# A change to a kernel

A Trainium2 kernel in Tile. Each change is traced through the code before it is run; then its result is given, and at the end why.

## The inputs

From the reference program:

~~~python
kernel_name = 'mk_prb_d4_jaxref_r8_529f4b'
~~~

The reference program's inputs, by name, type and shape:

~~~text
L0_attn_x: float32 [2, 1024, 128]
L0_attn_Wq: float32 [8, 128, 128]
L0_attn_bq: float32 [8, 128]
L0_attn_Wk: float32 [8, 128, 128]
L0_attn_bk: float32 [8, 128]
L0_attn_Wv: float32 [8, 128, 128]
L0_attn_bv: float32 [8, 128]
L0_attn_Wo: float32 [8, 128, 128]
L0_attn_bo: float32 [8, 128]
L0_attn_ln1_s: float32 [8, 128]
L0_attn_ln1_b: float32 [8, 128]
L0_attn_Wf1: float32 [8, 128, 512]
L0_attn_bf1: float32 [8, 512]
L0_attn_Wf2: float32 [8, 512, 128]
L0_attn_bf2: float32 [8, 128]
L0_attn_ln2_s: float32 [8, 128]
L0_attn_ln2_b: float32 [8, 128]
L0_ffn_in_proj_w: float32 [384, 128]
L0_ffn_in_proj_b: float32 [384]
L0_ffn_out_proj_w: float32 [128, 128]
L0_ffn_out_proj_b: float32 [128]
L0_ffn_ln1_g: float32 [128]
L0_ffn_ln1_b: float32 [128]
L0_ffn_ln2_g: float32 [128]
L0_ffn_ln2_b: float32 [128]
L0_ffn_w_group: float32 [128, 4]
L0_ffn_b_group: float32 [4]
L0_ffn_w_expert: float32 [4, 128, 2]
L0_ffn_b_expert: float32 [4, 2]
L0_ffn_w1: float32 [8, 128, 256]
L0_ffn_b1: float32 [8, 256]
L0_ffn_w2: float32 [8, 256, 128]
L0_ffn_b2: float32 [8, 128]
L1_attn_Wq: float32 [128, 128]
L1_attn_Wk: float32 [128, 128]
L1_attn_Wv: float32 [128, 128]
L1_attn_Wf: float32 [128, 256]
L1_attn_g_norm_w: float32 [32]
L1_attn_Wo: float32 [128, 128]
L1_ffn_gate_w: float32 [8, 128]
L1_ffn_W1: float32 [8, 128, 128]
L1_ffn_b1: float32 [8, 128]
L1_ffn_W2: float32 [8, 128, 128]
L1_ffn_b2: float32 [8, 128]
L2_attn_W_in: float32 [128, 512]
L2_attn_conv_w: float32 [256, 1, 4]
L2_attn_conv_b: float32 [256]
L2_attn_W_x: float32 [256, 33]
L2_attn_W_dt: float32 [1, 256]
L2_attn_b_dt: float32 [256]
L2_attn_A_log: float32 [256, 16]
L2_attn_D_param: float32 [256]
L2_attn_W_out: float32 [256, 128]
L2_ffn_gate_w: float32 [14, 128]
L2_ffn_w1: float32 [14, 128, 256]
L2_ffn_b1: float32 [14, 256]
L2_ffn_w2: float32 [14, 256, 128]
L2_ffn_b2: float32 [14, 128]
L3_attn_Wq: float32 [128, 128]
L3_attn_bq: float32 [128]
L3_attn_Wk: float32 [128, 128]
L3_attn_bk: float32 [128]
L3_attn_Wv: float32 [128, 128]
L3_attn_bv: float32 [128]
L3_attn_Wo: float32 [128, 128]
L3_attn_bo: float32 [128]
L3_ffn_w_gate: float32 [352, 128]
L3_ffn_w_up: float32 [352, 128]
L3_ffn_w_down: float32 [128, 352]
~~~

## The kernel

This version passes the check below. Parts that the changes do not touch are left out, as marked.

~~~python
import math
from contextlib import ExitStack, nullcontext
import concourse.bass as bass
import concourse.tile as tile
from concourse import mybir
from concourse._compat import with_exitstack
from concourse.masks import make_identity
F32 = mybir.dt.float32
BF16 = mybir.dt.bfloat16
I32 = mybir.dt.int32
AF = mybir.ActivationFunctionType
ALU = mybir.AluOpType
AX = mybir.AxisListType
PSUM = bass.MemoryType.PSUM
P = 128
B = 2
S = 1024
T = B * S
D = 128
NT = T // P
NTB = S // P
CH = 512
# ... lines 23 to 30 left out
L2_DI, L2_DS, L2_DC = 256, 16, 4
# ... lines 32 to 37 left out
def mm(c, out, lhsT, rhs, start=True, stop=True):
    c.nc.tensor.matmul(out, lhsT, rhs, start=start, stop=stop)
# ... lines 40 to 44 left out
def tt(c, out, a, b, op):
    c.nc.vector.tensor_tensor(out, a, b, op)
# ... lines 47 to 54 left out
    c.ident = cp.tile([P, P], F32, tag="ident", name="ident")
# ... lines 56 to 107 left out
    c.cols = {}
    loaded = []
    for n, rows in enumerate((rows1, rows2)):
# ... lines 111 to 113 left out
        at = 0
# ... lines 115 to 126 left out
        for n, (rt, rows, total) in enumerate(loaded):
            pt = ps.tile([P, total], F32, tag="mm", name=f"rows_ps{n}")
# ... lines 129 to 136 left out
def layernorm(c, sb, ps, r, out, n, eps, g=None, b=None, tag="ln", tags=("ln_sq", "ln_fac"), ptag="mm"):
    nc = c.nc
    xc = ps.tile([P, n], F32, tag=ptag, name=f"{tag}_xc")
# ... lines 140 to 146 left out
    nc.scalar.activation(fac, fac, AF.Exp, scale=-0.5)
# ... lines 148 to 152 left out
def layernorm_all(c, x, out, eps, name):
    tc = c.tc
    with tc.tile_pool(name=f"{name}_sb", bufs=2) as sb, tc.tile_pool(name=f"{name}_ps", bufs=3, space=PSUM) as ps:
        for b in range(B):
            layernorm(c, sb, ps, x[:, b * S : (b + 1) * S], out[:, b * S : (b + 1) * S], S, eps, tag=f"{name}{b}")
def transpose_cols(c, ps, out, rows, name, tag="tr"):
    E = rows.shape[2]
    for q in range(NT // 4):
        pt = ps.tile([E, CH], F32, tag=tag, name=f"{name}_t{q}")
# ... lines 162 to 164 left out
def softmax_last(c, sb, x, name):
    nc = c.nc
    _, A, E = x.shape
# ... lines 168 to 175 left out
def first_max(c, sb, x, name):
    nc = c.nc
    _, A, E = x.shape
# ... lines 179 to 183 left out
    first = sb.tile([P, A], F32, tag=f"{name}_f", name=f"{name}_f")
# ... lines 185 to 192 left out
def top_two(c, sb, p, name):
    _, A, E = p.shape
    m1, oh1 = first_max(c, sb, p, f"{name}_1")
    rest = sb.tile([P, A, E], F32, tag=f"{name}_rest", name=f"{name}_rest")
    c.nc.vector.scalar_tensor_tensor(rest, oh1, -4.0, p, ALU.mult, ALU.add)
    m2, oh2 = first_max(c, sb, rest, f"{name}_2")
# ... lines 199 to 201 left out
    E, nf = w1.shape[0], F // P
    for e in range(E):
        w1t = sb.tile([P, F], F32, tag="w1", name=f"{name}_w1_{e}", bufs=4)
        nc.sync.dma_start(w1t, w1[e])
        w2t = sb.tile([P, nf, D], F32, tag="w2", name=f"{name}_w2_{e}", bufs=4)
# ... lines 207 to 220 left out
def split3(c, wk, x, out, name, bufs=2, rtag="split_r", p=P):
# ... lines 222 to 224 left out
    rest = wk.tile([p, n], F32, tag=rtag, name=f"{name}_r", bufs=bufs)
# ... lines 226 to 228 left out
def l0_mha(c, w, xT, xnT, r, again=False):
    nc, tc = c.nc, c.tc
    HG, HD, NP, NR = 4, 8, 3, 75
    NG = L0_NHEAD // HG
    HT = NTB // 2
    LEAD = 24
    scale = 1.0 / math.sqrt(D // L0_NHEAD)
    with ExitStack() as es:
        wp = es.enter_context(tc.tile_pool(name="mha_w", bufs=1))
        wk = es.enter_context(tc.tile_pool(name="mha_wk", bufs=2))
        dp = es.enter_context(tc.tile_pool(name="mha_d", bufs=1, space=bass.MemoryType.DRAM))
        ps = es.enter_context(tc.tile_pool(name="mha_ps", bufs=3, space=PSUM))
# ... lines 241 to 248 left out
            pt = ps.tile([P, CH], F32, tag="mm", name=f"pt{q}")
# ... lines 250 to 284 left out
            pt = ps.tile([P, 3, D], F32, tag="mm", name="pt_w")
# ... lines 286 to 295 left out
            xc = ps.tile([P, CH], F32, tag="mm", name=f"n0_xc{tag}")
# ... lines 297 to 302 left out
            var = ps.tile([P, CH], F32, tag="mm", name=f"n0_var{tag}")
# ... lines 304 to 312 left out
                pq = ps.tile([P, CH], F32, tag="mm", name=f"pq{b}_{o}_{a}")
# ... lines 314 to 320 left out
                x3 = wk.tile([P, NP, CH], BF16, tag="x3", name=f"x3{b}_{o}_{a}", bufs=4)
# ... lines 322 to 334 left out
            pv = ps.tile([P, 4, D], F32, tag="mm", name=f"pv{b}_{g}")
# ... lines 336 to 351 left out
            pt2 = ps.tile([P, NG, D], F32, tag="mm", name="pt_wo")
# ... lines 353 to 387 left out
            sc = ps.tile([P, S], F32, tag="mm", name=f"sc{m}")
# ... lines 389 to 399 left out
            pm = ps.tile([NP * HG, CH], BF16, tag="mm", name=f"pm{s}_{h}")
# ... lines 401 to 414 left out
        def finish(b, h, osb, step):
            tag = f"{b}_{h}"
            cs = slice(h * CH, (h + 1) * CH)
            sums = ps.tile([16, CH], F32, tag="mm", name=f"sums{tag}")
# ... lines 419 to 429 left out
                    rb = ps.tile([P, 2, CH], F32, tag="mm", name=f"rb{tag}_{g}")
# ... lines 431 to 434 left out
            def project():
                po = ps.tile([P, CH], F32, tag="mm", name=f"po{tag}")
                for g in range(NG):
                    mm(c, po, woT[:, g, :], osb[:, g, cs], g == 0, g == NG - 1)
                at = slice(b * S + h * CH, b * S + (h + 1) * CH)
                nc.vector.scalar_tensor_tensor(r[:, at], po, c.cols["m_ob"], xnT[:, at], ALU.add, ALU.add)
# ... lines 441 to 458 left out
        with tc.manual_schedule(engines={mybir.EngineType.PE}):
# ... lines 460 to 471 left out
            for m in range(LEAD + n_max):
# ... lines 473 to 475 left out
                if n >= 0:
# ... lines 477 to 480 left out
                    cs = slice(h * CH, (h + 1) * CH)
# ... lines 482 to 485 left out
                    st = ps.tile([P, 2 * CH], F32, tag="mm", name=f"st{n}")
# ... lines 487 to 542 left out
    c.slots = {}
    for name, cap in MOE_CAP.items():
        n = (MOE_E[name] * cap + P) // P
        c.slots[name] = {}
# ... lines 547 to 553 left out
def token_rows(c, sb, ps, xT, name):
    nc = c.nc
    rows = sb.tile([P, NT, D], F32, tag="rows", name=f"{name}_rows")
    for q in range(NT // 4):
        pt = ps.tile([P, CH], F32, tag="q", name=f"{name}_pr{q}")
# ... lines 559 to 563 left out
def places(c, sb, ps, ohs, cap, name, all_or_none):
    nc = c.nc
    K, E = len(ohs), ohs[0].shape[2]
    used = ohs[0]
    if K > 1:
        used = sb.tile([P, NT, E], F32, tag="used", name=f"{name}_used")
        tt(c, used, ohs[0], ohs[1], ALU.add)
    uf = used.rearrange("p t e -> p (t e)")
    pr = ps.tile([P, 2, CH // 2], F32, tag="q", name=f"{name}_rank")
    mm(c, pr[:, 0, : NT * E], c.not_before, uf)
    mm(c, pr[:, 1, : NT * E], c.ones, uf)
    less, tot = (pr[:, n, : NT * E].rearrange("p (t e) -> p e t", e=E) for n in range(2))
# ... lines 576 to 586 left out
    if all_or_none:
# ... lines 588 to 590 left out
    else:
        mask = sb.tile([P, E, NT], F32, tag="sums", name=f"{name}_mask")
        nc.vector.tensor_scalar(mask, incl, cap - 0.5, None, ALU.is_lt)
    nc.vector.scalar_tensor_tensor(incl, bcast_last(c.iota[:, :E], NT), float(cap), incl, ALU.mult, ALU.add)
    spare = sb.tile([P, 1], F32, tag="spare", name=f"{name}_spare")
    nc.vector.tensor_scalar(spare, c.row_of, float(E * cap), None, ALU.add)
    nc.vector.scalar_tensor_tensor(incl, incl, spare, mask, ALU.subtract, ALU.mult)
    nc.vector.tensor_scalar(incl, incl, spare, None, ALU.add)
    pos = sb.tile([P, K, NT], F32, tag="pos", name=f"{name}_pos")
    for k, oh in enumerate(ohs):
        pick = sb.tile([P, NT, E], F32, tag="pick", name=f"{name}_pick{k}")
        tt(c, pick, oh, incl.rearrange("p e t -> p t e"), ALU.mult)
        nc.vector.tensor_reduce(pos[:, k, :], pick, AX.X, ALU.add)
# ... lines 604 to 610 stand in the diff
    R = cap // P
    xs, ys = c.slots[name]["x"], c.slots[name]["y"]
    rows = token_rows(c, sb, ps, xT, name)
    pos, count, keep = places(c, sb, ps, ohs, cap, name, all_or_none)
    if all_or_none:
        for k, oh in enumerate(ohs):
            tt(c, oh, oh, bcast_mid(keep, NT), ALU.mult)
            kept = sb.tile([P, NT], F32, tag="kept", name=f"{name}_kept{k}")
            nc.vector.tensor_reduce(kept, oh, AX.X, ALU.add)
            tt(c, gates[k], gates[k], kept, ALU.mult)
    else:
        over = sb.tile([P, 1], F32, tag="over", name=f"{name}_over")
        nc.vector.tensor_reduce(over, count, AX.X, ALU.max)
        n = int(name[1])
        nc.vector.tensor_scalar(c.bad[:, n : n + 1], over, cap + 0.5, None, ALU.is_gt)
    yield
    for t in range(NT):
        for k in range(K):
# ... lines 629 to 655 stand in the diff
            for f in range(nf):
# ... lines 657 to 681 stand in the diff
    combT = sb.tile([E, T], F32, tag="combT", name=f"{name}_combT")
    b2t = sb.tile([E, D], F32, tag="b2", name=f"{name}_b2d")
    nc.sync.dma_start(b2t, b2)
    for oh, g in zip(ohs, gates):
        tt(c, oh, oh, bcast_last(g, E), ALU.mult)
    if len(ohs) > 1:
        tt(c, ohs[0], ohs[0], ohs[1], ALU.add)
    if keep is not None:
        tt(c, ohs[0], ohs[0], bcast_mid(keep, NT), ALU.mult)
    transpose_cols(c, ps, combT, ohs[0], name, tag="q")
    with tc.tile_pool(name=f"{name}_acc", bufs=1, space=PSUM) as pa, tc.tile_pool(name=f"{name}_pd", bufs=1, space=PSUM) as pd:
        acc = [pa.tile([P, CH], F32, tag=f"acc{ch}", name=f"{name}_acc{ch}") for ch in range(NCH)]
        for ch in range(NCH):
            mm(c, acc[ch], b2t, combT[:, ch * CH : (ch + 1) * CH], True, False)
        experts(c, sb, pd, acc, xT, w1, w2, b1, combT, F, func, name, out_chunk)
def l0_attn(c, w, xnT, xT):
    nc, tc = c.nc, c.tc
    with tc.tile_pool(name="a0_w", bufs=2) as wp, tc.tile_pool(name="a0", bufs=2) as sb, tc.tile_pool(
        name="a0_y", bufs=1
    ) as yp, tc.tile_pool(name="a0_ps", bufs=3, space=PSUM) as ps:
        y = [xnT[:, b * S : (b + 1) * S] for b in range(B)]
        NF = L0_F // P
        for l in range(L0_LAYERS):
# ... lines 705 to 711 left out
            def col(key, l=l):
                return c.cols[key][:, l : l + 1]
            def elu1(pq, bias, out, ksum, tag):
                e = sb.tile([P, S], F32, tag="e", name=f"a0_e{tag}")
                nc.scalar.activation(e, pq, AF.Exp, bias=bias)
# ... lines 717 to 719 left out
            Q, woc, ob = [None] * B, [None] * B, [None] * B
            lns = [None] * B
            for b in range(B):
                tag = f"{l}_{b}"
                pk = ps.tile([P, S], F32, tag="mm", name=f"a0_pk{tag}")
                mm_wide(c, pk, wqkvo[:, 1, :], y[b])
                K = sb.tile([P, S], F32, tag="K", name=f"a0_K{tag}")
                ksum = sb.tile([P, 1], F32, tag="ksum", name=f"a0_ksum{tag}")
                elu1(pk, col("bk"), K, ksum, f"k{tag}")
                pv = ps.tile([P, S], F32, tag="mm", name=f"a0_pv{tag}")
# ... lines 730 to 732 left out
                pq = ps.tile([P, S], F32, tag="mm", name=f"a0_pq{tag}")
# ... lines 734 to 744 left out
                pb = ps.tile([P, 1], F32, tag="mm", name=f"a0_pb{tag}")
# ... lines 746 to 748 left out
            yield
            for b in range(B):
                nc.scalar.activation(Q[b], Q[b], AF.Ln, scale=lns[b], bias=c.tiny)
            r = [None] * B
            for b in range(B):
                nc.scalar.activation(Q[b], Q[b], AF.Tanh, scale=0.5)
                pa = ps.tile([P, S], F32, tag="mm", name=f"a0_pa{l}_{b}")
                mm_wide(c, pa, woc[b], Q[b])
                r[b] = sb.tile([P, S], F32, tag="r", name=f"a0_r{l}_{b}")
                nc.scalar.activation(r[b], pa, AF.Gelu_apprx_tanh, bias=ob[b])
                tt(c, r[b], r[b], y[b], ALU.add)
            yield
            x1 = [None] * B
            for b in range(B):
                x1[b] = sb.tile([P, S], F32, tag="x1", name=f"a0_x1{l}_{b}")
                layernorm(c, sb, ps, r[b], x1[b], S, 1e-6, col("ln1_s"), col("ln1_b"), tag=f"a0_n1{l}_{b}")
            for b in range(B):
                yield
                h = sb.tile([P, NF, S], F32, tag="h", name=f"a0_h{l}_{b}")
                for f in range(NF):
                    ph = ps.tile([P, S], F32, tag="mm", name=f"a0_ph{l}_{b}_{f}")
                    mm_wide(c, ph, wf1[:, f * P : (f + 1) * P], x1[b])
                    nc.scalar.activation(
                        h[:, f, :], ph, AF.Gelu_apprx_tanh, bias=c.cols["bf1"][:, 4 * l + f : 4 * l + f + 1]
                    )
                pf = ps.tile([P, S], F32, tag="mm", name=f"a0_pf{l}_{b}")
                for f in range(NF):
                    mm_wide(c, pf, wf2[:, f, :], h[:, f, :], f == 0, f == NF - 1)
                r[b] = sb.tile([P, S], F32, tag="r", name=f"a0_r2{l}_{b}")
                nc.scalar.activation(r[b], pf, AF.Gelu_apprx_tanh, bias=col("bf2"))
                tt(c, r[b], r[b], x1[b], ALU.add)
            for b in range(B):
                y[b] = yp.tile([P, S], F32, tag=f"y{b}", name=f"a0_y{l}_{b}")
                layernorm(c, sb, ps, r[b], y[b], S, 1e-6, col("ln2_s"), col("ln2_b"), tag=f"a0_n2{l}_{b}")
# ... lines 783 to 791 stand in the diff
def l0_experts(c, w, sb, ps, x, x1, r, general):
    nc, cols = c.nc, c.cols
    for ch in range(NCH):
        cs = slice(ch * CH, (ch + 1) * CH)
        layernorm(c, sb, ps, r[:, cs], x1[:, cs], CH, 1e-5, cols["m_ln1_g"], cols["m_ln1_b"], tag=f"n0a{ch}", ptag="q")
        yield
    ohs, gates = l0_route(c, w, sb, ps, x1)
    yield
    def out_chunk(ch, acc):
        cs = slice(ch * CH, (ch + 1) * CH)
        tt(c, r[:, cs], x1[:, cs], acc, ALU.add)
    args = (w["L0_ffn_w1"], w["L0_ffn_w2"], cols["l0_b1"], w["L0_ffn_b2"], L0_EF, AF.Relu)
    if general:
        dense_moe(c, sb, "m0", x1, ohs, gates, None, *args, ps, out_chunk)
    else:
        yield from moe_sparse(c, sb, ps, "m0", x1, ohs, gates, *args, out_chunk)
    for ch in range(NCH):
        cs = slice(ch * CH, (ch + 1) * CH)
        layernorm(c, sb, ps, r[:, cs], x1[:, cs], CH, 1e-5, cols["m_ln2_g"], cols["m_ln2_b"], tag=f"n0b{ch}", ptag="q")
        tt(c, x[:, cs], x[:, cs], x1[:, cs], ALU.add)
        yield
def layer0(c, w, xT, xnT, general=False):
    tc = c.tc
    with tc.tile_pool(name="l0", bufs=1) as sb:
        r = sb.tile([P, T], F32, tag="r0", name="l0_r")
        l0_mha(c, w, xT, xnT, r, general)
        with tc.tile_pool(name="e0", bufs=1) as s2, tc.tile_pool(name="e0_ps", bufs=2, space=PSUM) as ps:
            x1 = s2.tile([P, T], F32, tag="x1", name="l0_x1")
            moe = l0_experts(c, w, s2, ps, xT, x1, r, general)
            if general:
                for _ in moe:
                    pass
            else:
                in_turn(l0_attn(c, w, xnT, xT), moe)
        if general:
            for _ in l0_attn(c, w, xnT, xT):
                pass
def l1_gsa_scan(c, w, xnT, oT):
    nc, tc = c.nc, c.tc
    HP = L1_H // 2
    with ExitStack() as es:
        wp = es.enter_context(tc.tile_pool(name="g_w", bufs=1))
        sb = es.enter_context(tc.tile_pool(name="g_sb", bufs=1))
        wk = es.enter_context(tc.tile_pool(name="g_wk", bufs=2))
        ps = es.enter_context(tc.tile_pool(name="g_ps", bufs=2, space=PSUM))
        pa = es.enter_context(tc.tile_pool(name="g_pa", bufs=1, space=PSUM))
# ... lines 838 to 857 left out
        for b in range(B):
# ... lines 859 to 879 left out
            po = pa.tile([P, S], F32, tag="po", name=f"l1_po{b}")
            for hp in range(HP):
# ... lines 882 to 887 left out
                for k in range(L1_K):
# ... lines 889 to 895 left out
                    pr = wk.tile([P, S], F32, tag="pr", name=f"l1_pr{tag}")
# ... lines 897 to 910 left out
                for v in range(L1_K):
# ... lines 912 to 917 left out
                    pr = wk.tile([P, S], F32, tag="pr", name=f"l1_pr2{tag}")
# ... lines 919 to 938 left out
def l1_gsa(c, w, xnT, oT):
# ... lines 940 to 942 left out
    with ExitStack() as es:
        wp = es.enter_context(tc.tile_pool(name="g_w", bufs=1))
        sb = es.enter_context(tc.tile_pool(name="g_sb", bufs=1))
        wk = es.enter_context(tc.tile_pool(name="g_wk", bufs=2))
# ... lines 947 to 961 left out
        first = wp.tile([P, S], F32, tag="first", name="first")
# ... lines 963 to 977 left out
        for n in range(4):
            qds.append(wp.tile([P, L1_H, P], F32, tag=f"qd{n}", name=f"l1_qd{n}"))
            nc.gpsimd.memset(qds[n], 0.0)
        with tc.tile_pool(name="g_ps0", bufs=3, space=PSUM) as ps:
            for b in range(B):
# ... lines 983 to 986 left out
                    pq = ps.tile([P, S], F32, tag="mm", name=f"l1_pq{b}_{n}")
# ... lines 988 to 991 left out
                for g in range(2):
                    gs = slice(4 * g, 4 * g + 4)
                    pk = ps.tile([P, 4, 2, D], F32, tag="mm", name=f"l1_pk{b}_{g}")
# ... lines 995 to 997 left out
                    nc.scalar.activation(kt[b][:, gs, :], pk[:, :, 0, :], AF.Silu)
                    nc.vector.tensor_copy(vt[b][:, gs, :], pk[:, :, 1, :])
                yield
            for b in range(B):
                xb = xnT[:, b * S : (b + 1) * S]
                ef.append(sb.tile([P, 2, S], F32, tag=f"ef{b}", name=f"l1_ef{b}"))
                sf.append(sb.tile([P, 2, S], F32, tag=f"sf{b}", name=f"l1_sf{b}"))
                for a in range(2):
                    pz = ps.tile([P, S], F32, tag="mm", name=f"l1_pz{b}_{a}")
                    mm_wide(c, pz, wf[:, a * P : (a + 1) * P], xb)
                    at = 2 * b + a
                    g = wk.tile([P, S], F32, tag="g", name=f"l1_g{b}_{a}")
                    nc.scalar.activation(g, pz, AF.Abs)
                    nc.scalar.activation(g, g, AF.Exp, scale=-1.0)
                    nc.scalar.activation(g, g, AF.Ln, bias=1.0)
                    nc.vector.scalar_tensor_tensor(g, pz, 0.0, g, ALU.min, ALU.subtract)
                    nc.scalar.activation(g, g, AF.Exp, scale=0.125)
                    s = wk.tile([P, S], F32, tag="s", name=f"l1_s{b}_{a}")
                    nc.vector.tensor_scalar(s, g, -1.0, 1.0, ALU.mult, ALU.add)
                    nc.vector.tensor_copy(first[:, 0:S:P], g[:, 0:S:P])
                    nc.vector.memset(g[:, 0:S:P], 0.0)
                    e = ef[b][:, a, :]
                    nc.vector.tensor_tensor_scan(e, g, first, 0.0, ALU.mult, ALU.add)
                    nc.vector.tensor_scalar(
                        stat[:, at * NTB : (at + 1) * NTB], e[:, P - 1 : S : P], 1e-14, None, ALU.is_ge
# ... lines 1023 to 1026 left out
                    yield
            ok = wp.tile([P, 1], F32, tag="ok", name="l1_okp")
            nc.vector.tensor_reduce(ok, stat, AX.X, ALU.min)
            nc.vector.tensor_scalar(c.bad[:, 1:2], ok, 0.5, None, ALU.is_lt)
        with tc.tile_pool(name="g_ps", bufs=1, space=PSUM) as ps:
            hk, hv = [None] * B, [None] * B
            for n in range(NTB):
                for b in range(B):
                    tag = f"{b}_{n}"
                    ts = slice(n * P, (n + 1) * P)
# ... lines 1037 to 1043 stand in the diff
                    tt(c, at, pa, bcast_mid(upto, L1_H), ALU.mult)
                    pr = ps.tile([P, 2, 2 * P], F32, tag="pr", name=f"l1_pr{tag}")
                    for a in range(2):
                        nc.tensor.transpose(pr[:, 0, a * P : (a + 1) * P], sf[b][:, a, ts], c.ident)
                    for a in range(2):
                        nc.tensor.transpose(pr[:, 1, a * P : (a + 1) * P], ef[b][:, a, ts], c.ident)
                    se = wk.tile([P, 2, 2 * P], F32, tag="se", name=f"l1_se{tag}")
                    nc.scalar.copy(se, pr)
# ... lines 1052 to 1054 left out
                    if n:
                        mm(c, lg.rearrange("p h m -> p (h m)"), q[b][:, ts], hk[b], True, False)
                    for h in range(L1_H):
                        mm(c, lg[:, h], at[:, h], ss[:, h * L1_M : (h + 1) * L1_M], n == 0, n == 0 or h == L1_H - 1)
# ... lines 1059 to 1063 left out
                    nc.scalar.activation(p, p, AF.Exp)
# ... lines 1065 to 1069 left out
                    pp = ps.tile([P, 2, P], F32, tag="pr", name=f"l1_pp{tag}")
                    for a in range(2):
                        nc.tensor.transpose(pp[:, a, :], pf[:, a * P : (a + 1) * P], c.ident)
                    pt = wk.tile([P, 2, P], F32, tag="pt", name=f"l1_pt{tag}")
                    nc.scalar.copy(pt, pp)
                    pw = ps.tile([P, 2, 2, 2 * P], F32, tag="pw", name=f"l1_pw{tag}")
                    for h in range(L1_H):
                        a, r = divmod(h, 2)
                        rows = slice(HF * r, HF * r + HF)
                        mm(c, pw[:, r, a, 0:P], sf[b][rows, a, ts], pt[rows, a, :])
# ... lines 1080 to 1082 left out
                    po = ps.tile([P, P], F32, tag="pu", name=f"l1_po{tag}")
# ... lines 1084 to 1086 left out
                    for h in range(L1_H):
                        hs = slice(32 * h, 32 * h + 32)
# ... lines 1089 to 1111 left out
                    end = (n + 1) * P - 1
# ... lines 1113 to 1118 left out
        with tc.tile_pool(name="g_ps1", bufs=2, space=PSUM) as ps:
            for b in range(B):
                ob = oT[:, b * S : (b + 1) * S]
                sq = wk.tile([P, S], F32, tag="s", name=f"l1_sq{b}")
                nc.scalar.activation(sq, ob, AF.Square)
                ms = ps.tile([P, S], F32, tag="mm", name=f"l1_ms{b}")
                mm_wide(c, ms, hmean.rearrange("p h v -> p (h v)"), sq)
                nc.scalar.activation(sq, ms, AF.Ln, bias=c.eps[1e-5])
                nc.scalar.activation(sq, sq, AF.Exp, scale=-0.5)
                nc.vector.scalar_tensor_tensor(ob, ob, c.cols["gnorm"], sq, ALU.mult, ALU.mult)
def transposed_weight(c, sb, ps, src, name, n=1, tag="tw"):
    nc = c.nc
    rows = src.shape[0]
    nat = sb.tile([rows, P], F32, tag=f"{name}_n", name=f"{name}_n")
    nc.sync.dma_start(nat, src)
    pt = ps.tile([P, rows], F32, tag=tag, name=f"{name}_p")
    nc.tensor.transpose(pt, nat, c.ident[:rows, :rows])
    out = sb.tile([P, rows], F32, tag=f"{name}_t", name=f"{name}_t")
    nc.vector.tensor_copy(out, pt)
    return out
def l1_route(c, w, sb, ps, xT):
    nc = c.nc
    E = L1_E
# ... lines 1142 to 1146 left out
    m1, oh1, m2, oh2 = top_two(c, sb, p, "r1")
    return [oh1, oh2], [m1, m2]
def l1_experts(c, w, sb, ps, x, xn, general):
    ohs, gates = l1_route(c, w, sb, ps, xn)
    yield
    def out_chunk(ch, acc):
        cs = slice(ch * CH, (ch + 1) * CH)
        tt(c, x[:, cs], x[:, cs], acc, ALU.add)
    args = (w["L1_ffn_W1"], w["L1_ffn_W2"], c.cols["l1_b1"], w["L1_ffn_b2"], L1_EF, AF.Relu)
    if general:
# ... lines 1157 to 1163 stand in the diff
    with tc.tile_pool(name="l1", bufs=1) as sb:
        oT = sb.tile([P, T], F32, tag="oT", name="l1_oT")
        wo = sb.tile([P, D], F32, tag="wo", name="l1_wo")
        nc.sync.dma_start(wo, w["L1_attn_Wo"])
        with tc.tile_pool(name="e1", bufs=1) as s2, tc.tile_pool(name="e1_ps", bufs=2, space=PSUM) as ps:
            moe = l1_experts(c, w, s2, ps, xT, xnT, general)
            if general:
# ... lines 1171 to 1177 stand in the diff
            for ch in range(NCH):
                cs = slice(ch * CH, (ch + 1) * CH)
                po = ps.tile([P, CH], F32, tag="po", name=f"l1_pr{ch}")
                mm(c, po, wo, oT[:, cs])
                tt(c, xT[:, cs], xT[:, cs], po, ALU.add)
def l2_mamba(c, w, xnT, xT):
    nc, tc = c.nc, c.tc
    NH = L2_DI // P
    NR = 2 * L2_DS + 1
# ... lines 1187 to 1198 stand in the diff
        w_x = wp.tile([P, NH, NR], F32, tag="w_x", name="w_x")
        nc.sync.dma_start(w_x, w["L2_attn_W_x"].rearrange("(a p) n -> p a n", p=P))
        w_dt = wp.tile([1, L2_DI], F32, tag="w_dt", name="w_dt")
        nc.sync.dma_start(w_dt, w["L2_attn_W_dt"])
        am = wp.tile([P, NH, L2_DS], F32, tag="am", name="am")
        nc.sync.dma_start(am, w["L2_attn_A_log"].rearrange("(a p) s -> p a s", p=P))
        w_out = wp.tile([P, NH, D], F32, tag="w_out", name="w_out")
        nc.sync.dma_start(w_out, w["L2_attn_W_out"].rearrange("(a p) d -> p a d", p=P))
        NK = 64 + L2_DS
        sel3 = wp.tile([NK, L2_DS, P], BF16, tag="sel3", name="sel3")
        nc.gpsimd.memset(sel3, 0.0)
        for l in range(3):
            rows = slice(32 * l, 32 * l + L2_DS)
            nc.vector.tensor_copy(sel3[rows], bcast_last(c.ident[rows, rows], P))
        cst = []
        for b in range(B):
            t = wp.tile([NK, S], BF16, tag=f"cst{b}", name=f"cst{b}")
# ... lines 1216 to 1225 stand in the diff
        xc, zs, dt, dx, bd = {}, {}, {}, {}, []
        for b in range(B):
            xb = xnT[:, b * S : (b + 1) * S]
            for a in range(NH):
                px = ps.tile([P, S], F32, tag="mm", name=f"px{b}_{a}")
                mm_wide(c, px, w_in[:, a * P : (a + 1) * P], xb)
                nc.scalar.copy(pre[a][:, PAD:], px)
                t = xc[b, a] = sb.tile([P, S], F32, tag=f"xc{b}{a}", name=f"xc{b}_{a}")
                bias = c.cols["conv_b"][:, a : a + 1]
                if b == 0:
                    nc.vector.tensor_scalar(t, pre[a][:, 0:S], cw[:, a, 0:1], None, ALU.mult)
                    for j in range(1, L2_DC):
                        nc.vector.scalar_tensor_tensor(t, pre[a][:, j : j + S], cw[:, a, j : j + 1], t, ALU.mult, ALU.add)
                    nc.scalar.activation(t, t, AF.Silu, bias=bias)
                else:
                    pv = ps.tile([P, S], F32, tag="mm", name=f"pcv{b}_{a}")
                    for o in range(0, S, CH):
                        for j in range(L2_DC):
                            mm(c, pv[:, o : o + CH], diag[:, a, j, :], pre[a][:, o + j : o + j + CH], j == 0, j == PAD)
                    nc.scalar.activation(t, pv, AF.Silu, bias=bias)
            for a in range(NH):
                pz = ps.tile([P, S], F32, tag="mm", name=f"pz{b}_{a}")
                mm_wide(c, pz, w_in[:, L2_DI + a * P : L2_DI + (a + 1) * P], xb)
                zs[b, a] = sb.tile([P, S], F32, tag=f"zs{b}{a}", name=f"zs{b}_{a}")
                nc.scalar.activation(zs[b, a], pz, AF.Silu)
            if b == 0:
                nc.scalar.activation(am, am, AF.Exp)
                nc.vector.tensor_scalar(am, am, -1.0, None, ALU.mult)
            pr = ps.tile([NR, S], F32, tag="mm", name=f"pdbc{b}")
            for k in range(2):
                cs = slice(k * CH, (k + 1) * CH)
                for a in range(NH):
                    mm(c, pr[:, cs], w_x[:, a, :], xc[b, a][:, cs], a == 0, a == NH - 1)
            rows = wk.tile([NR, S], F32, tag="rowsd", name=f"rows{b}", bufs=1)
            nc.scalar.copy(rows, pr)
            d = dp.tile([L2_DS, S], F32, tag=f"bd{b}", name=f"bd{b}")
# ... lines 1262 to 1268 stand in the diff
            yield
            eng = nc.gpsimd if b else nc.vector
            for a in range(NH):
                bias = c.cols["b_dt"][:, a : a + 1]
                pd = ps.tile([P, S], F32, tag="mm", name=f"pd{b}_{a}")
                mm_wide(c, pd, w_dt[:, a * P : (a + 1) * P], rows[0:1, :])
                t = dt[b, a] = sb.tile([P, S], F32, tag=f"dt{b}{a}", name=f"dt{b}_{a}")
                nc.vector.tensor_scalar(t, pd, bias, 0.0, ALU.add, ALU.max)
                e = dx[b, a] = sb.tile([P, S], F32, tag=f"dx{b}{a}", name=f"dx{b}_{a}")
                nc.scalar.activation(e, pd, AF.Abs, bias=bias)
                nc.scalar.activation(e, e, AF.Exp, scale=-1.0)
                w1 = wk.tile([P, S], F32, tag="h", name=f"w1{b}_{a}")
                nc.vector.tensor_scalar(w1, e, 1.0, None, ALU.add)
                nc.vector.scalar_tensor_tensor(e, w1, 1.0, e, ALU.subtract, ALU.subtract)
                nc.scalar.activation(w1, w1, AF.Ln)
                eng.tensor_tensor(w1, w1, e, ALU.subtract)
                eng.tensor_tensor(t, t, w1, ALU.add)
# ... lines 1286 to 1339 stand in the diff
    wr = transposed_weight(c, sb, ps, w["L2_ffn_gate_w"], "r2_w", tag="q")
    lg = router_logits(c, ps, xT, wr, E, "r2")
    p = sb.tile([P, NT, E], F32, tag="p", name="r2_p")
    nc.vector.tensor_copy(p, lg)
    softmax_last(c, sb, p, "r2_s")
    m1, oh1, m2, oh2 = top_two(c, sb, p, "r2")
    s = sb.tile([P, NT], F32, tag="s", name="r2_sum")
    tt(c, s, m1, m2, ALU.add)
    nc.vector.tensor_scalar(s, s, 1e-10, None, ALU.max)
    nc.vector.reciprocal(s, s)
    tt(c, m1, m1, s, ALU.mult)
    tt(c, m2, m2, s, ALU.mult)
    return [oh1, oh2], [m1, m2]
def l2_experts(c, w, sb, ps, x, xn, general):
    nc = c.nc
    ohs, gates = l2_route(c, w, sb, ps, xn)
    yield
    def out_chunk(ch, acc):
        cs = slice(ch * CH, (ch + 1) * CH)
        t = sb.tile([P, CH], F32, tag="clip", name=f"m2_clip{ch}")
        tt(c, t, xn[:, cs], acc, ALU.add)
        nc.vector.tensor_scalar(t, t, -100.0, 100.0, ALU.max, ALU.min)
        tt(c, x[:, cs], x[:, cs], t, ALU.add)
    args = (w["L2_ffn_w1"], w["L2_ffn_w2"], c.cols["l2_b1"], w["L2_ffn_b2"], L2_EF, AF.Gelu)
# ... lines 1364 to 1370 stand in the diff
    with tc.tile_pool(name="e2", bufs=1) as s2, tc.tile_pool(name="e2_ps", bufs=2, space=PSUM) as ps:
        moe = l2_experts(c, w, s2, ps, xT, xnT, general)
        if general:
# ... lines 1374 to 1380 stand in the diff
def l3_attn(c, w, xnT, oT):
    nc, tc = c.nc, c.tc
    scale = D ** -0.5
    with ExitStack() as es:
        wp = es.enter_context(tc.tile_pool(name="t_w", bufs=1))
        sb = es.enter_context(tc.tile_pool(name="t_sb", bufs=1))
        wk = es.enter_context(tc.tile_pool(name="t_wk", bufs=2))
        wT = {}
        with tc.tile_pool(name="t_ps0", bufs=2, space=PSUM) as ps0:
# ... lines 1390 to 1398 left out
        ps = es.enter_context(tc.tile_pool(name="t_ps", bufs=2, space=PSUM))
        pt = es.enter_context(tc.tile_pool(name="t_pt", bufs=1, space=PSUM))
        po = es.enter_context(tc.tile_pool(name="t_po", bufs=2, space=PSUM))
        for b in range(B):
            xb = xnT[:, b * S : (b + 1) * S]
            qT = sb.tile([P, S], F32, tag="qT", name=f"t_q{b}")
            kT = sb.tile([P, S], F32, tag="kT", name=f"t_k{b}")
            for key, dst, bias in (("Wq", qT, "l3_bq"), ("Wk", kT, "l3_bk")):
                pq = ps.tile([P, S], F32, tag="mm", name=f"t_p{key}{b}")
                mm_wide(c, pq, wT[key], xb)
                nc.vector.tensor_scalar(dst, pq, c.cols[bias], None, ALU.add)
            v = sb.tile([P, NTB, D], F32, tag="v", name=f"t_v{b}")
            pv = ps.tile([P, NTB, D], F32, tag="mm", name=f"t_pv{b}")
# ... lines 1412 to 1415 left out
            for t in range(NTB):
                n = (t + 1) * P
                sc = ps.tile([P, S], F32, tag="mm", name=f"t_sc{b}_{t}")
# ... lines 1419 to 1428 left out
                su = wk.tile([P, 1], F32, tag="su", name=f"t_su{b}_{t}")
# ... lines 1430 to 1467 left out
def layer3(c, w, xT, xnT, out):
    nc, tc = c.nc, c.tc
    layernorm_all(c, xT, xnT, 1e-5, "n3")
    I = L3_I
    NI = (I + P - 1) // P
    TG = 4
    with tc.tile_pool(name="l3", bufs=1) as sb:
        oT = sb.tile([P, T], F32, tag="oT", name="l3_oT")
# ... lines 1476 to 1481 left out
        with tc.tile_pool(name="f_ps0", bufs=2, space=PSUM) as ps:
            woT = transposed_weight(c, sb, ps, w["L3_attn_Wo"], "l3_wo")
            with tc.tile_pool(name="f_q0", bufs=1) as qp:
# ... lines 1485 to 1506 left out
            with tc.tile_pool(name="f_q1", bufs=1) as qp:
# ... lines 1508 to 1522 left out
        with tc.tile_pool(name="f", bufs=2) as fp, tc.tile_pool(name="f_ps", bufs=2, space=PSUM) as ps:
            for q in range(NT // TG):
# ... lines 1525 to 1536 left out
                for j in range(TG):
                    t = q * TG + j
                    ts = slice(t * P, (t + 1) * P)
# ... lines 1540 to 1557 left out
def four_layers(ctx: ExitStack, tc: tile.TileContext, w: dict, out: bass.AP):
    c = Ctx()
    c.nc, c.tc = tc.nc, tc
    xp = ctx.enter_context(tc.tile_pool(name="x", bufs=1))
    c.const = ctx.enter_context(tc.tile_pool(name="const", bufs=1))
    xT = xp.tile([P, T], F32, tag="xT", name="xT")
    xnT = xp.tile([P, T], F32, tag="xnT", name="xnT")
    c.dram = ctx.enter_context(tc.tile_pool(name="slots", bufs=1, space=bass.MemoryType.DRAM))
    for general in (False, True):
        if general:
            with tc.tile_pool(name="flag", bufs=1) as sb, tc.tile_pool(name="flag_ps", bufs=1, space=PSUM) as ps:
                worst = sb.tile([P, 1], F32, tag="worst", name="worst")
                c.nc.vector.tensor_reduce(worst, c.bad, AX.X, ALU.max)
                pc = ps.tile([1, 1], F32, tag="pc", name="bad_pc")
# ... lines 1572 to 1581 left out
def kernel(**inputs):
# ... lines 1583 to 1588 left out
    arrays, args = {}, {}
# ... lines 1590 to 1592 left out
        args[name] = nc.dram_tensor(f"in_{name}_dram", a.shape, _mybir.dt.from_np(a.dtype), kind="ExternalInput").ap()
    outs = []
    for i, (shape, dtype) in enumerate(_OUTS):
        dt = _mybir.dt.from_np(_np.dtype(dtype))
        outs.append(nc.dram_tensor(f"out_{i}_dram", shape, dt, kind="ExternalOutput").ap())
# ... lines 1598 to 1601 left out
~~~

## The check

Each version is built for the chip and then run in the instruction-level simulator with its race detector on. The run must end, and the outputs must be finite and agree with the reference within bounds. A version can fail by a data race, a semaphore race, a deadlock, NaN or inf, wrong values, a read of memory that it has not written, or a refusal by the build. The simulator fills memory that was never written with NaN and refuses most reads of bytes that still belong to an earlier tile. Tile gives a tile its slot at its first write; tiles of one tag take their slots in the order in which the code first writes them, while other ready work may be reordered; a deadlock over slots is found when the kernel is built.

## Change 1, to the kernel above

~~~diff
--- before.py
+++ after.py
@@ -604,7 +604,7 @@
     rows = sb.tile([P, K, NT], I32, tag="posi", name=f"{name}_posi")
     nc.vector.tensor_copy(rows, pos)
     return rows, count, keep
-def moe_sparse(c, sb, ps, name, xT, ohs, gates, w1, w2, b1, b2, F, func, out_chunk, all_or_none=False):
+def moe_sparse(c, sb, ps, name, xT, ohs, gates, w1, w2, b1, b2, F, func, out_chunk, all_or_none=False, group=4, fine=False):
     nc = c.nc
     E, K, nf = w1.shape[0], len(ohs), F // P
     cap = MOE_CAP[name]
@@ -629,27 +629,37 @@
             nc.gpsimd.indirect_dma_start(
                 xs[:, :], bass.IndirectOffsetOnAxis(ap=pos[:, k, t : t + 1], axis=0), rows[:, t, :], None
             )
-    yield
+        if t % 4 == 3:
+            yield
     b2t = sb.tile([E, D], F32, tag="b2", name=f"{name}_b2")
     nc.sync.dma_start(b2t, b2)
-    for e in range(E):
+    def load(e):
         w1t = sb.tile([P, F], F32, tag="w1", name=f"{name}_w1_{e}", bufs=3)
         nc.sync.dma_start(w1t, w1[e])
         w2t = sb.tile([P, nf, D], F32, tag="w2", name=f"{name}_w2_{e}", bufs=3)
         nc.sync.dma_start(w2t, w2[e].rearrange("(f p) d -> p f d", p=P))
         xe = sb.tile([P, R, D], F32, tag="xe", name=f"{name}_xe{e}", bufs=3)
-        part = slice(e * cap, (e + 1) * cap)
-        nc.sync.dma_start(xe, xs[part, :].rearrange("(p r) d -> p r d", p=P))
+        nc.sync.dma_start(xe, xs[e * cap : (e + 1) * cap, :].rearrange("(p r) d -> p r d", p=P))
+        return w1t, w2t, xe
+    loaded = [load(0), load(1)]
+    for e in range(E):
+        w1t, w2t, xe = loaded[e]
+        if e + 2 < E:
+            loaded.append(load(e + 2))
         pt = ps.tile([P, cap], F32, tag="q", name=f"{name}_pt{e}")
         for r in range(R):
             nc.tensor.transpose(pt[:, r * P : (r + 1) * P], xe[:, r, :], c.ident)
         xeT = sb.tile([P, cap], F32, tag="xeT", name=f"{name}_xeT{e}", bufs=2)
         nc.scalar.copy(xeT, pt)
+        if fine:
+            yield
         h = sb.tile([P, nf, cap], F32, tag="h", name=f"{name}_h{e}", bufs=2)
         for f in range(nf):
             ph = ps.tile([P, cap], F32, tag="q", name=f"{name}_ph{e}_{f}")
             mm(c, ph, w1t[:, f * P : (f + 1) * P], xeT)
             nc.scalar.activation(h[:, f, :], ph, func, bias=b1[:, e * nf + f : e * nf + f + 1])
+        if fine:
+            yield
         py = ps.tile([P, R, D], F32, tag="q", name=f"{name}_py{e}")
         for r in range(R):
             mm(c, py[:, r, :], c.sel[:E, e, :], b2t, True, False)
@@ -657,25 +667,35 @@
                 mm(c, py[:, r, :], h[:, f, r * P : (r + 1) * P], w2t[:, f, :], False, f == nf - 1)
         ye = sb.tile([P, R, D], F32, tag="ye", name=f"{name}_ye{e}", bufs=2)
         nc.scalar.copy(ye, py)
-        nc.sync.dma_start(ys[part, :].rearrange("(p r) d -> p r d", p=P), ye)
+        nc.sync.dma_start(ys[e * cap : (e + 1) * cap, :].rearrange("(p r) d -> p r d", p=P), ye)
         yield
-    for t in range(NT):
-        for k in range(K):
-            g = sb.tile([P, D], F32, tag="yg", name=f"{name}_yg{t}_{k}", bufs=6)
-            nc.gpsimd.indirect_dma_start(
-                g, None, ys[:, :], bass.IndirectOffsetOnAxis(ap=pos[:, k, t : t + 1], axis=0)
-            )
-            gate = gates[k][:, t : t + 1]
-            if k == 0:
-                nc.vector.tensor_scalar(rows[:, t, :], g, gate, None, ALU.mult)
-            else:
-                nc.vector.scalar_tensor_tensor(rows[:, t, :], g, gate, rows[:, t, :], ALU.mult, ALU.add)
-        if t % 4 == 3:
-            yield
-            pt = ps.tile([P, CH], F32, tag="q", name=f"{name}_back{t}")
-            for j in range(4):
-                nc.tensor.transpose(pt[:, j * P : (j + 1) * P], rows[:, t - 3 + j, :], c.ident)
-            out_chunk(t // 4, pt)
+    got = []
+    def fetch(t0):
+        for t in range(t0, min(NT, t0 + group)):
+            gs = []
+            for k in range(K):
+                g = sb.tile([P, D], F32, tag="yg", name=f"{name}_yg{t}_{k}", bufs=2 * group * K)
+                nc.gpsimd.indirect_dma_start(
+                    g, None, ys[:, :], bass.IndirectOffsetOnAxis(ap=pos[:, k, t : t + 1], axis=0)
+                )
+                gs.append(g)
+            got.append(gs)
+    fetch(0)
+    for t0 in range(0, NT, group):
+        yield
+        fetch(t0 + group)
+        for t in range(t0, t0 + group):
+            for k in range(K):
+                gate = gates[k][:, t : t + 1]
+                if k == 0:
+                    nc.vector.tensor_scalar(rows[:, t, :], got[t][k], gate, None, ALU.mult)
+                else:
+                    nc.vector.scalar_tensor_tensor(rows[:, t, :], got[t][k], gate, rows[:, t, :], ALU.mult, ALU.add)
+            if t % 4 == 3:
+                pt = ps.tile([P, CH], F32, tag="q", name=f"{name}_back{t}")
+                for j in range(4):
+                    nc.tensor.transpose(pt[:, j * P : (j + 1) * P], rows[:, t - 3 + j, :], c.ident)
+                out_chunk(t // 4, pt)
 def dense_moe(c, sb, name, xT, ohs, gates, keep, w1, w2, b1, b2, F, func, ps, out_chunk):
     nc, tc = c.nc, c.tc
     E = w1.shape[0]
@@ -783,9 +803,11 @@
         for b in range(B):
             xb = xT[:, b * S : (b + 1) * S]
             tt(c, xb, xb, y[b], ALU.add)
-def in_turn(first, second, every=1):
+def in_turn(first, second, lead=0, pause=(0, 0)):
+    for _ in range(lead):
+        next(second, None)
     for n, _ in enumerate(first):
-        if n % every == 0:
+        if not 0 <= n - pause[0] < pause[1]:
             next(second, None)
     for _ in second:
         pass
@@ -1037,7 +1059,7 @@
                     qd = qds[(2 * n + b) % 4]
                     for h in range(L1_H):
                         rows = slice(32 * h, 32 * h + 32)
-                        nc.gpsimd.tensor_copy(qd[rows, h, :], q[b][rows, ts])
+                        nc.scalar.copy(qd[rows, h, :], q[b][rows, ts])
                     pa = ps.tile([P, L1_H, P], F32, tag="pa", name=f"l1_pa{tag}")
                     mm(c, pa.rearrange("p h t -> p (h t)"), k[b][:, ts], qd.rearrange("p h t -> p (h t)"))
                     at = wk.tile([P, L1_H, P], F32, tag="at", name=f"l1_at{tag}")
@@ -1157,7 +1179,7 @@
         keep = places(c, sb, ps, ohs, MOE_CAP["m1"], "m1", True)[2]
         dense_moe(c, sb, "m1", xn, ohs, gates, keep, *args, ps, out_chunk)
     else:
-        yield from moe_sparse(c, sb, ps, "m1", xn, ohs, gates, *args, out_chunk, all_or_none=True)
+        yield from moe_sparse(c, sb, ps, "m1", xn, ohs, gates, *args, out_chunk, all_or_none=True, group=2)
 def layer1(c, w, xT, xnT, general=False):
     nc, tc = c.nc, c.tc
     layernorm_all(c, xT, xnT, 1e-5, "n1")
@@ -1171,7 +1193,7 @@
                 for _ in moe:
                     pass
             else:
-                in_turn(l1_gsa(c, w, xnT, oT), moe)
+                in_turn(l1_gsa(c, w, xnT, oT), moe, lead=1, pause=(14, 1))
         if general:
             l1_gsa_scan(c, w, xnT, oT)
         with tc.tile_pool(name="o1_ps", bufs=4, space=PSUM) as ps:
@@ -1187,12 +1209,12 @@
     with ExitStack() as es:
         wp = es.enter_context(tc.tile_pool(name="s_w", bufs=1))
         sb = es.enter_context(tc.tile_pool(name="s_sb", bufs=1))
-        wk = es.enter_context(tc.tile_pool(name="s_wk", bufs=2))
-        bp = es.enter_context(tc.tile_pool(name="s_bp", bufs=4))
         dp = es.enter_context(tc.tile_pool(name="s_d", bufs=1, space=bass.MemoryType.DRAM))
         prep = es.enter_context(ExitStack())
+        pw = prep.enter_context(tc.tile_pool(name="s_pw", bufs=1))
+        wk = prep.enter_context(tc.tile_pool(name="s_pk", bufs=2))
         ps = prep.enter_context(tc.tile_pool(name="s_ps", bufs=3, space=PSUM))
-        w_in = wp.tile([P, 2 * L2_DI], F32, tag="w_in", name="w_in")
+        w_in = pw.tile([P, 2 * L2_DI], F32, tag="w_in", name="w_in")
         nc.sync.dma_start(w_in, w["L2_attn_W_in"])
         cw = wp.tile([P, NH, L2_DC], F32, tag="cw", name="cw")
         nc.sync.dma_start(cw, w["L2_attn_conv_w"].rearrange("(a p) o k -> p a (o k)", p=P))
@@ -1216,10 +1238,10 @@
             nc.gpsimd.memset(t, 0.0)
             cst.append(t)
         PAD = L2_DC - 1
-        pre = [wp.tile([P, PAD + S], F32, tag=f"pre{a}", name=f"pre{a}") for a in range(NH)]
+        pre = [pw.tile([P, PAD + S], F32, tag=f"pre{a}", name=f"pre{a}") for a in range(NH)]
         for a in range(NH):
             nc.vector.memset(pre[a][:, 0:PAD], 0.0)
-        diag = bp.tile([P, NH, L2_DC, P], F32, tag="bb", name="diag")
+        diag = wk.tile([P, NH, L2_DC, P], F32, tag="diag", name="diag", bufs=1)
         for a in range(NH):
             for j in range(L2_DC):
                 nc.vector.tensor_scalar(diag[:, a, j, :], c.ident, cw[:, a, j : j + 1], None, ALU.mult)
@@ -1262,7 +1284,7 @@
             nc.sync.dma_start(d, rows[1 : 1 + L2_DS, :])
             bd.append(d)
             for o in range(0, S, CH):
-                x3 = bp.tile([NR, 3, CH], BF16, tag="bb", name=f"s_x3{b}_{o}")
+                x3 = wk.tile([NR, 3, CH], BF16, tag="x3", name=f"s_x3{b}_{o}")
                 split3(c, wk, rows[:, o : o + CH], x3, f"s_sp{b}_{o}", rtag="u", p=NR)
                 for l in range(3):
                     nc.sync.dma_start(cst[b][32 * l : 32 * l + L2_DS, o : o + CH], x3[1 + L2_DS :, l, :])
@@ -1286,54 +1308,90 @@
                 eng.tensor_tensor(e, t, xc[b, a], ALU.mult)
             yield
         prep.close()
-        pa = es.enter_context(tc.tile_pool(name="s_pa", bufs=1, space=PSUM))
-        late = [None]
-        def mult(h, py, b, s, tag, o):
-            pc = pa.tile([P, CH], F32, tag="pc", name=f"pc{tag}_{o}")
-            mm(c, pc, sel3[:, s, :], cst[b][:, o : o + CH])
-            pr = wk.tile([P, CH], F32, tag="prh", name=f"spr{tag}_{o}", bufs=3)
-            tt(c, pr, h[:, o : o + CH], pc, ALU.mult)
-            mm(c, py[:, o : o + CH], c.ident, pr, s == 0, s == L2_DS - 1)
-        def end(b, a, py):
-            y = dx[b, a]
-            nc.vector.scalar_tensor_tensor(y, xc[b, a], c.cols["D"][:, a : a + 1], py, ALU.mult, ALU.add)
-            eng = nc.gpsimd if b == 0 or a == 0 else nc.vector
-            eng.tensor_tensor(y, y, zs[b, a], ALU.mult)
-            if a < NH - 1:
-                return
-            for o in range(0, S, CH):
-                po = pa.tile([P, CH], F32, tag="pc", name=f"s_po{b}_{o}")
-                for k in range(NH):
-                    mm(c, po, w_out[:, k, :], dx[b, k][:, o : o + CH], k == 0, k == NH - 1)
-                xo = xT[:, b * S + o : b * S + o + CH]
-                tt(c, xo, xo, po, ALU.add)
+        pa = es.enter_context(tc.tile_pool(name="s_pa", bufs=2, space=PSUM))
+        wk = es.enter_context(tc.tile_pool(name="s_wk", bufs=3))
+        bp = es.enter_context(tc.tile_pool(name="s_bp", bufs=18))
+        N = 2 * B * NH * L2_DS
+        carry = {}
         for b in range(B):
             for a in range(NH):
-                py = pa.tile([P, S], F32, tag="py", name=f"py{b}_{a}")
-                for s in range(L2_DS):
-                    tag = f"{b}_{a}_{s}"
-                    bb = bp.tile([P, S], F32, tag="bb", name=f"bb{tag}")
-                    nc.sync.dma_start(bb, bd[b][s].partition_broadcast(P))
-                    u = wk.tile([P, S], F32, tag="u", name=f"su{tag}")
-                    nc.gpsimd.tensor_tensor(u, dx[b, a], bb, ALU.mult)
-                    h = wk.tile([P, S], F32, tag="h", name=f"sh{tag}")
-                    for o in (0, CH):
-                        da = pa.tile([P, CH], F32, tag="da", name=f"da{tag}_{o}", bufs=3)
-                        nc.scalar.activation(da, dt[b, a][:, o : o + CH], AF.Exp, scale=am[:, a, s : s + 1])
-                        nc.vector.tensor_tensor_scan(
-                            h[:, o : o + CH], da, u[:, o : o + CH], h[:, o - 1 : o] if o else 0.0, ALU.mult, ALU.add
-                        )
-                        if o == 0 and late[0]:
-                            late[0]()
-                            late[0] = None
-                    mult(h, py, b, s, tag, 0)
-                    def rest(h=h, py=py, b=b, a=a, s=s, tag=tag):
-                        mult(h, py, b, s, tag, CH)
-                        if s == L2_DS - 1:
-                            end(b, a, py)
-                    late[0] = rest
+                carry[b, a] = wp.tile([P, L2_DS], F32, tag=f"carry{b}{a}", name=f"carry{b}{a}")
+        bb, us, das, hs, pcs, pys = {}, {}, {}, {}, {}, {}
+        def at(k):
+            r, s = divmod(k, L2_DS)
+            r, a = divmod(r, NH)
+            b, o = divmod(r, 2)
+            return b, o, a, s
+        def load(k):
+            if k < N:
+                b, o, a, s = at(k)
+                if a == 0:
+                    t = bb[2 * b + o, s] = bp.tile([P, CH], F32, tag="bb", name=f"bb{k}")
+                    nc.sync.dma_start(t, bd[b][s, o * CH : (o + 1) * CH].partition_broadcast(P))
+        def inputs(k):
+            if k < N:
+                b, o, a, s = at(k)
+                us[k] = wk.tile([P, CH], F32, tag="su", name=f"su{k}")
+                nc.gpsimd.tensor_tensor(us[k], dx[b, a][:, o * CH : (o + 1) * CH], bb[2 * b + o, s], ALU.mult)
+        def decays(k):
+            if k < N:
+                b, o, a, s = at(k)
+                das[k] = pa.tile([P, CH], F32, tag="da", name=f"da{k}", bufs=3)
+                nc.scalar.activation(das[k], dt[b, a][:, o * CH : (o + 1) * CH], AF.Exp, scale=am[:, a, s : s + 1])
+        def scan(k):
+            b, o, a, s = at(k)
+            hs[k] = wk.tile([P, CH], F32, tag="sh", name=f"sh{k}")
+            nc.vector.tensor_tensor_scan(
+                hs[k], das[k], us[k], carry[b, a][:, s : s + 1] if o else 0.0, ALU.mult, ALU.add
+            )
+        def rows_c(k):
+            if k < N:
+                b, o, a, s = at(k)
+                pcs[k] = pa.tile([P, CH], F32, tag="pc", name=f"pc{k}")
+                mm(c, pcs[k], sel3[:, s, :], cst[b][:, o * CH : (o + 1) * CH])
+        def end(b, o, a, py):
+            cs = slice(o * CH, (o + 1) * CH)
+            y = dx[b, a][:, cs]
+            nc.vector.scalar_tensor_tensor(y, xc[b, a][:, cs], c.cols["D"][:, a : a + 1], py, ALU.mult, ALU.add)
+            nc.gpsimd.tensor_tensor(y, y, zs[b, a][:, cs], ALU.mult)
+        def project(b, o):
+            po = pa.tile([P, CH], F32, tag="pc", name=f"s_po{b}_{o}")
+            for a in range(NH):
+                mm(c, po, w_out[:, a, :], dx[b, a][:, o * CH : (o + 1) * CH], a == 0, a == NH - 1)
+            xo = xT[:, b * S + o * CH : b * S + (o + 1) * CH]
+            tt(c, xo, xo, po, ALU.add)
+        with tc.manual_schedule():
+            for k in range(19):
+                load(k)
+            inputs(0)
+            inputs(1)
+            decays(0)
+            decays(1)
+            rows_c(0)
+            for k in range(N + 1):
+                load(k + 19)
+                inputs(k + 2)
+                decays(k + 2)
+                if k < N:
+                    scan(k)
+                rows_c(k + 1)
+                if k:
+                    b, o, a, s = at(k - 1)
+                    if o == 0:
+                        nc.scalar.copy(carry[b, a][:, s : s + 1], hs[k - 1][:, CH - 1 : CH])
+                    if s == 0:
+                        pys[b, o, a] = pa.tile([P, CH], F32, tag="py", name=f"py{b}_{o}_{a}", bufs=1)
+                    py = pys[b, o, a]
+                    pr = wk.tile([P, CH], F32, tag="prh", name=f"spr{k - 1}")
+                    tt(c, pr, hs[k - 1], pcs[k - 1], ALU.mult)
+                    mm(c, py, c.ident, pr, s == 0, s == L2_DS - 1)
+                    if s == L2_DS - 1:
+                        end(b, o, a, py)
+                    if s == 4 and a == 0 and b + o:
+                        project(*divmod(2 * b + o - 1, 2))
+                if k % 2 == 1:
                     yield
-        late[0]()
+            project(1, 1)
 def l2_route(c, w, sb, ps, xT):
     nc = c.nc
     E = L2_E
@@ -1364,7 +1422,7 @@
     if general:
         dense_moe(c, sb, "m2", xn, ohs, gates, None, *args, ps, out_chunk)
     else:
-        yield from moe_sparse(c, sb, ps, "m2", xn, ohs, gates, *args, out_chunk)
+        yield from moe_sparse(c, sb, ps, "m2", xn, ohs, gates, *args, out_chunk, group=1, fine=True)
 def layer2(c, w, xT, xnT, general=False):
     tc = c.tc
     layernorm_all(c, xT, xnT, 1e-5, "n2")
@@ -1374,7 +1432,7 @@
             for _ in moe:
                 pass
         else:
-            in_turn(l2_mamba(c, w, xnT, xT), moe)
+            in_turn(l2_mamba(c, w, xnT, xT), moe, lead=2)
     if general:
         for _ in l2_mamba(c, w, xnT, xT):
             pass
~~~

### Trace

1. The hunks, in order.
 - `moe_sparse`: new `group`, `fine`. The scatter loop yields every fourth `t`. Expert loads become `load(e)`, two ahead, tags `w1`, `w2`, `xe` (3 slots each). The gather becomes `fetch`, tag `yg` with `2 * group * K` slots.
 - `in_turn`: `lead` and `pause` replace `every`.
 - `l1_gsa`: the `qd` copy moves from gpsimd to scalar. Layer 1 passes `group=2, lead=1, pause=(14, 1)`.
 - `l2_mamba` preparation: `w_in`, `pre`, `diag`, `x3` go to pools `s_pw`, `s_pk`, closed by `prep.close()`.
 - `l2_mamba` main part: flat loop over N = 128 half-rows; tags `bb` (18), `su`, `sh`, `prh` (3 each), PSUM `da` (3), `pc` (2), `py` (1), new `carry` tiles, all under `tc.manual_schedule()`.
 - Layer 2 passes `group=1, fine=True, lead=2`.

2. Expert loads. Does `loaded.append(load(e + 2))` need a fourth slot? At e = 0 the tiles 0, 1, 2 fill three slots. At e = 1, tile 3 takes the slot of tile 0, whose last readers (the transposes, the `w1t` and `w2t` matmuls) were written in trip 0. At e = E-1 nothing is loaded. The slice `xs[e * cap : (e + 1) * cap, :]` equals the old `part`. Closed.

3. Gather. With `group=1, K=2` there are 4 `yg` slots. `fetch(0)` takes 2, trip t0 = 0 fetches t = 1 into the other 2 and then consumes t = 0; trip 1 fetches t = 2 into the slots just consumed. The last trip calls `fetch(16)`, whose `range(16, min(NT, 17))` is empty. Groups 1, 2 and 4 divide NT = 16, so `got[t]` always exists. `rows[:, t - 3 + j, :]` is filled before the transposes at t = 3, 7, 11, 15. The gathers follow the last `ys` store in the code, on a pool tile whose accesses Tile tracks.

4. `in_turn`. With `pause=(0, 0)` the test `0 <= n < 0` is false, so every trip advances `second`. With `(14, 1)` only n = 14 is skipped, and the final `for _ in second` drains it. `lead=2` emits the layer 2 route and the first four token tiles' scatters; they read `xnT`, already written by `layernorm_all`. Nothing breaks.

5. The `qd` copy. `nc.scalar.copy(qd[rows, h, :], q[b][rows, ts])` starts at partitions 0, 32, 64, 96 on both sides, SBUF to SBUF; ScalarE can access both. The zeros elsewhere still come from `nc.gpsimd.memset(qds[n], 0.0)`. Legal.

6. Preparation pools. Is any closed tile read after `prep.close()`? The later part reads `dx`, `dt`, `xc`, `zs` (`sb`), `am`, `sel3`, `cst`, `w_out` (`wp`) and `bd` (DRAM). None is in `s_pw` or `s_pk`, and `wk` is rebound. PSUM after the close: `da` 3 + `pc` 2 + `py` 1 banks, plus `e2_ps` with tag `q` at 2, is 8 of 8. SBUF: the new streaming pools hold 18 × 2 KiB + 9 × 2 KiB = 54 KiB, against about 52 KiB of old ones; the total cannot be formed from the printed lines, and the growth is small.

7. `bb` slots. The prologue loads k = 0..15 (a = 0), 16 tiles. At k = 13 and 14, `load(32)` and `load(33)` take slots 17 and 18. At k = 15, `load(34)` needs the slot of tile 0, last read by `inputs(16)`, written at k = 14. The margin of one trip holds for the other s; in the next group `load(66)` at k = 47 needs tile 32, last read by `inputs(48)` at k = 46. Closed.

8. `su`, `da`, `sh`. `inputs(k + 2)` and `decays(k + 2)` reuse the slots of k-1, read by `scan(k - 1)` one trip earlier. `hs[k]` reuses `hs[k - 3]`, last read in trip k-2. `carry` column s is written by `nc.scalar.copy` in the o = 0 pass, 32 steps before the o = 1 scan reads it. The single `py` slot is next written after `end` has been written. Closed.

9. `pc` has two slots: `pa` has `bufs=2` and the call gives no override. At trip k the code writes `rows_c(k + 1)` before `tt(c, pr, hs[k - 1], pcs[k - 1], ALU.mult)`. Is that already a cycle? At k = 1, `pcs[2]` must wait for the reader of `pcs[0]`, which stands later in the code but on VectorE. VectorE reaches it after `scan(1)`, and neither needs `pcs[2]`. With order held per engine, which `manual_schedule(engines={mybir.EngineType.PE})` elsewhere suggests, TensorE waits and goes on. It leaves no spare slot: after `rows_c(k + 1)` both slots belong to `pcs[k]` and `pcs[k + 1]`.

10. `project` takes a tile of the same tag: `po = pa.tile([P, CH], F32, tag="pc", ...)`. Where does its slot come from? The first call is at `s == 4 and a == 0 and b + o`, that is at(36) = (b 0, o 1, a 0, s 4), in trip k = 37. In that trip the order is:
 - TensorE: `rows_c(38)`, which takes the slot of `pcs[36]` once it is read; the `py` matmul of step 36; then the `po` matmuls.
 - VectorE: `scan(37)`, the product reading `pcs[36]`, then `tt(c, xo, xo, po, ALU.add)`; in trip 38, `scan(38)` and the product reading `pcs[37]`.
 The live tiles at the `po` matmul are `pcs[37]` and `pcs[38]`. The earlier one, `pcs[37]`, is freed only by the VectorE product in trip 38. The product that frees `pcs[38]` is in trip 39.

11. Can VectorE reach that product before the `xo` add? `with tc.manual_schedule():` names no subset of engines, so VectorE also keeps the written order. The add stands before it and reads `po`. Hence `po` waits for a slot, the slot for the product on `pcs[37]`, that product for the add ahead of it, and the add for `po`: a closed cycle. Neither the MoE instructions emitted at `yield` nor anything else can release a `pc` slot. Were the manual order a single order over all engines, step 9 would already stop at k = 1, with the same kind of failure.

12. Remaining places. `project(1, 1)` after the block finds all `pcs` consumed and would be safe. The arithmetic of `end` and of `divmod(2 * b + o - 1, 2)` is right: (0,0), (0,1), (1,0) are projected one group late. The new DRAM slice for `bb` is a contiguous half of the same row. No wrong index appears.

13. Weighing: the only fault found is the third simultaneous claim on two `pc` slots, at trip 37 or earlier, independent of timing. It is a matter of slots, so it would be met while the kernel is built, before any value exists. The one reservation is the reading of the bare `manual_schedule()` as binding VectorE; with VectorE free to reorder, the cycle would open. The forecast is a deadlock over `pc`.

Verdict before the run: it deadlocks (chance of passing: 7 in 100).

### Result

The version deadlocked.

~~~text
DeadlockException: Deadlock detected!
Tile su41_9293 (needed by I-9294, InstTensorTensor from kernel.py::1335) is waiting for a slot of tag 'su' of pool 's_wk' (bufs=3); all of that tag's slots are held by su38_9243, su39_9254, su40_9282.
Tile s_po0_0_9265 (needed by I-9266, InstMatmult from kernel.py::39) is waiting for a slot of tag 'pc' of pool 's_pa' (bufs=2); all of that tag's slots are held by pc37_9249, pc38_9260.
If the tiles on a line above must be live at the same time, raise bufs= for their tag or give some of them another tag.
  line 1656, in kernel: with _tile.TileContext(nc) as tc:
~~~

## Trying a fix

Steps 10 and 11 found this: `s_po0_0` waits while `pc37` and `pc38` hold both `pc` slots. The `su41` line follows: its slot needs `scan(38)`, queued behind the `xo` add. `rows_c(k + 1)` must follow the product and `project`; a third slot would make nine banks.

~~~diff
--- before.py
+++ after.py
@@ -1375,5 +1375,4 @@
                 if k < N:
                     scan(k)
-                rows_c(k + 1)
                 if k:
                     b, o, a, s = at(k - 1)
@@ -1390,4 +1389,5 @@
                     if s == 4 and a == 0 and b + o:
                         project(*divmod(2 * b + o - 1, 2))
+                rows_c(k + 1)
                 if k % 2 == 1:
                     yield
~~~

At trip 37 `po` takes the slot of `pcs[36]`, already read by the product written before it; `pcs[38]` then takes the slot that the `xo` add frees. Each `pc` wait now points to earlier code, and `pcs[k + 1]` still precedes its product in trip k + 2. Banks stay at eight. The remaining risk is a hidden fault. Chance of passing: 82 in 100.

The patched version passed the check.

The run confirms that slots and written order now close without a race or wrong values, and that the hidden fault feared did not appear; the patched version was not run on a chip. The patch cures the fault. It gives up the early `rows_c(k + 1)`, which now queues behind the `py` matmul in trips 1 to 126. "must follow" is too strong: `po` under tag `da` looks possible too, untested. No other printed place needs mending.

## Why change 1 failed

The rule comes from the code and the message together: two slots, three live tiles, and written order kept on each engine. GpSimd stood in trip 39 while VectorE stood in trip 37, so the order is per engine. Before the change `mult` wrote each `pc` tile and its product together, so no unread `pc` tile was live at `s_po`, and no `manual_schedule` stood in the printed lines there.

On a chip. The build stops while the instructions are being ordered, so no program exists and nothing reaches a chip.

The trace in hindsight. The cause was reached. Steps 10 and 11 decided it.

Step 4 is false in "the first four token tiles' scatters": a `yield` stands before `for t in range(NT):`, so the second advance ends after `places`, with no scatter.

Step 6 is inexact in "about 52 KiB of old ones": the printed tiles of the old `s_wk` and `s_bp` make 42 KiB (u 8, h 8, prh 6, rowsd 4, bb 16); 52 is reached only with `w_in` and `pre` added.

Step 12 is false in "after the block": `project(1, 1)` is indented under `with tc.manual_schedule():`, so it follows the loop but stands inside the block. It is still safe there, since every product that reads `pcs` is written before it.

The doubt about the bare `manual_schedule()`, a guess in steps 9, 11 and 13, is settled: VectorE was bound. The patched version passed with that block kept.

To carry over. When a hand-ordered software pipeline prefetches into a two-slot PSUM tag, check every occasional tile of that tag: count the live tiles at its first write, and see whether the reader that frees a slot stands behind an instruction that needs the new tile.
